# Softmax pass: the accumulation into the node sums is split into a scaling and an adding part, run two groups behind, with the tensor and vector stage orders rearranged

A Trainium2 kernel in raw Bass, reviewed for correctness before it was run.

## The reference

~~~python
import numpy as np
import jax
import jax.numpy as jnp
def _softmax(x, axis=-1):
    return jax.nn.softmax(x, axis=axis)
def _gelu(x):
    return jax.nn.gelu(x, approximate=True)
def _silu(x):
    return jax.nn.silu(x)
def _sigmoid(x):
    return jax.nn.sigmoid(x)
def _layernorm(x, axis=-1, eps=1e-05):
    m = jnp.mean(x, axis=axis, keepdims=True)
    v = jnp.var(x, axis=axis, keepdims=True)
    return (x - m) / jnp.sqrt(v + eps)
def _scatter_add(tgt, idx, src, axis=0):
    return tgt.at[idx].add(src)
def _segment_sum(src, seg, n):
    return jax.ops.segment_sum(src, seg, n)
kernel_name = 'mk_gnn_preln_d4_gnn_r8_73004a'
def setup_inputs(seed: int=0):
    np.random.seed(seed)
    _w = jnp.asarray
    def _rec_inputs():
        import jax
        import jax.numpy as jnp
        _gk = jax.random.key(seed)
        x = -8.776e-05 + 1 * jax.random.normal(jax.random.fold_in(_gk, 1), (5000, 128), jnp.float32)
        _s = jax.random.randint(jax.random.fold_in(_gk, 2), (40000,), 0, 5000, jnp.int32)
        _d = jax.random.randint(jax.random.fold_in(_gk, 3), (40000,), 0, 5000, jnp.int32)
        _loop = jnp.arange(5000, dtype=jnp.int32)
        src = jnp.concatenate([_s, _d, _loop])
        dst = jnp.concatenate([_d, _s, _loop])
        _o = jnp.argsort(dst, stable=True)
        src = src[_o]
        dst = dst[_o]
        return (x, src, dst)
    x, src, dst = _rec_inputs()
    def _L0_gnn_setup():
        import jax, jax.numpy as jnp
        import numpy as np
        N = 5000
        E = 80000
        F_IN = 128
        F_OUT = 128
        EPS = 1e-06
        key = jax.random.key(seed)
        k1, k2, k3, k4, k5 = jax.random.split(key, 5)
        x = jax.random.normal(k1, (N, F_IN), dtype=jnp.float32)
        row = jax.random.randint(k2, (E,), 0, N, dtype=jnp.int32)
        col = jax.random.randint(k3, (E,), 0, N, dtype=jnp.int32)
        W = jax.random.normal(k4, (F_OUT, F_IN), dtype=jnp.float32) * (1.0 / np.sqrt(F_IN))
        b = jax.random.normal(k5, (F_OUT,), dtype=jnp.float32) * 0.01
        return {'x': x, 'row': row, 'col': col, 'W': W, 'b': b}
    _L0_gnn_all = _L0_gnn_setup()
    _L0_gnn_in = {k: v for k, v in _L0_gnn_all.items() if k in ('W', 'b')}
    del _L0_gnn_all
    def _L1_gnn_setup():
        import jax, jax.numpy as jnp
        import numpy as np
        N_NODES = 6250
        N_EDGES = 100000
        D = 128
        key = jax.random.key(seed)
        ks = jax.random.split(key, 6)
        feat = jax.random.normal(ks[0], (N_NODES, D), dtype=jnp.float32)
        src = jax.random.randint(ks[1], (N_EDGES,), 0, N_NODES)
        dst = jax.random.randint(ks[2], (N_EDGES,), 0, N_NODES)
        W_edge = jax.random.normal(ks[3], (D, 2 * D), dtype=jnp.float32) * (1.0 / np.sqrt(2 * D))
        W_node = jax.random.normal(ks[4], (D, D), dtype=jnp.float32) * (1.0 / np.sqrt(D))
        b_node = jax.random.normal(ks[5], (D,), dtype=jnp.float32) * 0.01
        return {'feat': feat, 'src': src, 'dst': dst, 'W_edge': W_edge, 'W_node': W_node, 'b_node': b_node}
    _L1_gnn_all = _L1_gnn_setup()
    _L1_gnn_in = {k: v for k, v in _L1_gnn_all.items() if k in ('W_edge', 'W_node', 'b_node')}
    del _L1_gnn_all
    def _L2_gnn_setup():
        import jax, jax.numpy as jnp
        import numpy as np
        N_NODES = 6250
        HEADS = 16
        HEAD_DIM = 8
        IN_DIM = 128
        HID = HEADS * HEAD_DIM
        NEG_SLOPE = 0.2
        def _gat_conv(x, src, dst, W, a_src, a_dst, bias):
            N = x.shape[0]
            xh = (x @ W).reshape(N, HEADS, HEAD_DIM)
            al_s = jnp.einsum('nhc,hc->nh', xh, a_src)
            al_d = jnp.einsum('nhc,hc->nh', xh, a_dst)
            e = jax.nn.leaky_relu(al_s[src] + al_d[dst], NEG_SLOPE)
            m = jax.ops.segment_max(e, dst, num_segments=N)
            m = jnp.where(jnp.isfinite(m), m, 0.0)
            ex = jnp.exp(e - m[dst])
            denom = jax.ops.segment_sum(ex, dst, num_segments=N)
            alpha = ex / (denom[dst] + 1e-16)
            msg = xh[src] * alpha[:, :, None]
            out = jax.ops.segment_sum(msg, dst, num_segments=N)
            return out.reshape(N, HID) + bias
        key = jax.random.key(seed)
        ks = jax.random.split(key, 12)
        s = 1.0 / np.sqrt(IN_DIM)
        s2 = 1.0 / np.sqrt(HID)
        return {'x': jax.random.normal(ks[0], (N_NODES, IN_DIM), jnp.float32), 'edge_index': jax.random.randint(ks[1], (2, 100000), 0, N_NODES, jnp.int64), 'W1': jax.random.normal(ks[2], (IN_DIM, HID), jnp.float32) * s, 'a_src1': jax.random.normal(ks[3], (HEADS, HEAD_DIM), jnp.float32) * s, 'a_dst1': jax.random.normal(ks[4], (HEADS, HEAD_DIM), jnp.float32) * s, 'b1': jnp.zeros((HID,), jnp.float32), 'W2': jax.random.normal(ks[5], (HID, HID), jnp.float32) * s2, 'a_src2': jax.random.normal(ks[6], (HEADS, HEAD_DIM), jnp.float32) * s2, 'a_dst2': jax.random.normal(ks[7], (HEADS, HEAD_DIM), jnp.float32) * s2, 'b2': jnp.zeros((HID,), jnp.float32)}
    _L2_gnn_all = _L2_gnn_setup()
    _L2_gnn_in = {k: v for k, v in _L2_gnn_all.items() if k in ('W1', 'a_src1', 'a_dst1', 'b1', 'W2', 'a_src2', 'a_dst2', 'b2')}
    del _L2_gnn_all
    def _L3_gnn_setup():
        import jax, jax.numpy as jnp
        import numpy as np
        N = 6250
        E = 100000
        D_IN = 128
        HEADS = 2
        C = 64
        key = jax.random.key(seed)
        ks = jax.random.split(key, 10)
        scale = 1.0 / np.sqrt(D_IN)
        x = jax.random.normal(ks[0], (N, D_IN), dtype=jnp.float32)
        edge_index = jax.random.randint(ks[1], (2, E), 0, N, dtype=jnp.int64)
        Wq = jax.random.normal(ks[2], (D_IN, HEADS * C), dtype=jnp.float32) * scale
        Wk = jax.random.normal(ks[3], (D_IN, HEADS * C), dtype=jnp.float32) * scale
        Wv = jax.random.normal(ks[4], (D_IN, HEADS * C), dtype=jnp.float32) * scale
        Wskip = jax.random.normal(ks[5], (D_IN, HEADS * C), dtype=jnp.float32) * scale
        bq = jnp.zeros((HEADS * C,), dtype=jnp.float32)
        bk = jnp.zeros((HEADS * C,), dtype=jnp.float32)
        bv = jnp.zeros((HEADS * C,), dtype=jnp.float32)
        bskip = jnp.zeros((HEADS * C,), dtype=jnp.float32)
        return {'x': x, 'edge_index': edge_index, 'Wq': Wq, 'bq': bq, 'Wk': Wk, 'bk': bk, 'Wv': Wv, 'bv': bv, 'Wskip': Wskip, 'bskip': bskip}
    _L3_gnn_all = _L3_gnn_setup()
    _L3_gnn_in = {k: v for k, v in _L3_gnn_all.items() if k in ('Wq', 'bq', 'Wk', 'bk', 'Wv', 'bv', 'Wskip', 'bskip')}
    del _L3_gnn_all
    return {'x': x, 'src': src, 'dst': dst, 'L0_gnn_W': _L0_gnn_in['W'], 'L0_gnn_b': _L0_gnn_in['b'], 'L1_gnn_W_edge': _L1_gnn_in['W_edge'], 'L1_gnn_W_node': _L1_gnn_in['W_node'], 'L1_gnn_b_node': _L1_gnn_in['b_node'], 'L2_gnn_W1': _L2_gnn_in['W1'], 'L2_gnn_a_src1': _L2_gnn_in['a_src1'], 'L2_gnn_a_dst1': _L2_gnn_in['a_dst1'], 'L2_gnn_b1': _L2_gnn_in['b1'], 'L2_gnn_W2': _L2_gnn_in['W2'], 'L2_gnn_a_src2': _L2_gnn_in['a_src2'], 'L2_gnn_a_dst2': _L2_gnn_in['a_dst2'], 'L2_gnn_b2': _L2_gnn_in['b2'], 'L3_gnn_Wq': _L3_gnn_in['Wq'], 'L3_gnn_bq': _L3_gnn_in['bq'], 'L3_gnn_Wk': _L3_gnn_in['Wk'], 'L3_gnn_bk': _L3_gnn_in['bk'], 'L3_gnn_Wv': _L3_gnn_in['Wv'], 'L3_gnn_bv': _L3_gnn_in['bv'], 'L3_gnn_Wskip': _L3_gnn_in['Wskip'], 'L3_gnn_bskip': _L3_gnn_in['bskip']}
def reference(x, src, dst, L0_gnn_W, L0_gnn_b, L1_gnn_W_edge, L1_gnn_W_node, L1_gnn_b_node, L2_gnn_W1, L2_gnn_a_src1, L2_gnn_a_dst1, L2_gnn_b1, L2_gnn_W2, L2_gnn_a_src2, L2_gnn_a_dst2, L2_gnn_b2, L3_gnn_Wq, L3_gnn_bq, L3_gnn_Wk, L3_gnn_bk, L3_gnn_Wv, L3_gnn_bv, L3_gnn_Wskip, L3_gnn_bskip):
    import jax
    import jax.numpy as jnp
    def _L0_gnn_ref(x, row, col, W, b):
        import jax, jax.numpy as jnp
        import numpy as np
        N = 5000
        E = 80000
        F_IN = 128
        F_OUT = 128
        EPS = 1e-06
        neigh_sum = jax.ops.segment_sum(x[col], row, num_segments=N)
        deg = jax.ops.segment_sum(jnp.ones((row.shape[0],), x.dtype), row, num_segments=N)
        neighbor_mean = neigh_sum / (deg[:, None] + EPS)
        return neighbor_mean @ W.T + b
    def _L1_gnn_ref(feat, src, dst, W_edge, W_node, b_node):
        import jax, jax.numpy as jnp
        import numpy as np
        N_NODES = 6250
        N_EDGES = 100000
        D = 128
        N = feat.shape[0]
        eh = jnp.concatenate([feat[src], feat[dst]], axis=1) @ W_edge.T
        eh = jax.nn.relu(eh)
        s = jax.ops.segment_sum(eh, dst, num_segments=N)
        cnt = jax.ops.segment_sum(jnp.ones((dst.shape[0],), feat.dtype), dst, num_segments=N)[:, None]
        h = jnp.where(cnt > 0, s / jnp.maximum(cnt, 1.0), 0.0)
        return jax.nn.relu(h @ W_node.T + b_node)
    def _L2_gnn_ref(x, edge_index, W1, a_src1, a_dst1, b1, W2, a_src2, a_dst2, b2):
        import jax, jax.numpy as jnp
        import numpy as np
        N_NODES = 6250
        HEADS = 16
        HEAD_DIM = 8
        IN_DIM = 128
        HID = HEADS * HEAD_DIM
        NEG_SLOPE = 0.2
        def _gat_conv(x, src, dst, W, a_src, a_dst, bias):
            N = x.shape[0]
            xh = (x @ W).reshape(N, HEADS, HEAD_DIM)
            al_s = jnp.einsum('nhc,hc->nh', xh, a_src)
            al_d = jnp.einsum('nhc,hc->nh', xh, a_dst)
            e = jax.nn.leaky_relu(al_s[src] + al_d[dst], NEG_SLOPE)
            m = jax.ops.segment_max(e, dst, num_segments=N)
            m = jnp.where(jnp.isfinite(m), m, 0.0)
            ex = jnp.exp(e - m[dst])
            denom = jax.ops.segment_sum(ex, dst, num_segments=N)
            alpha = ex / (denom[dst] + 1e-16)
            msg = xh[src] * alpha[:, :, None]
            out = jax.ops.segment_sum(msg, dst, num_segments=N)
            return out.reshape(N, HID) + bias
        N = x.shape[0]
        loops = jnp.arange(N, dtype=edge_index.dtype)
        src = jnp.concatenate([edge_index[0], loops])
        dst = jnp.concatenate([edge_index[1], loops])
        h = jax.nn.elu(_gat_conv(x, src, dst, W1, a_src1, a_dst1, b1))
        h = _gat_conv(h, src, dst, W2, a_src2, a_dst2, b2)
        return h
    def _L3_gnn_ref(x, edge_index, Wq, bq, Wk, bk, Wv, bv, Wskip, bskip):
        import jax, jax.numpy as jnp
        import numpy as np
        N = 6250
        E = 100000
        D_IN = 128
        HEADS = 2
        C = 64
        n = x.shape[0]
        src, dst = (edge_index[0], edge_index[1])
        q = (x @ Wq + bq).reshape(n, HEADS, C)
        k = (x @ Wk + bk).reshape(n, HEADS, C)
        v = (x @ Wv + bv).reshape(n, HEADS, C)
        alpha = (q[dst] * k[src]).sum(-1) * (1.0 / np.sqrt(C)).astype(np.float32)
        m = jax.ops.segment_max(alpha, dst, num_segments=n)
        a = jnp.exp(alpha - m[dst])
        denom = jax.ops.segment_sum(a, dst, num_segments=n)
        agg = jax.ops.segment_sum(a[:, :, None] * v[src], dst, num_segments=n)
        agg = agg / jnp.maximum(denom, 1e-16)[:, :, None]
        out = agg.reshape(n, HEADS * C) + (x @ Wskip + bskip)
        return out
    edge_index = jnp.stack([src, dst])
    h = jnp.maximum(_layernorm(x, axis=-1), 0.0)
    x = x + _L0_gnn_ref(h, src, dst, L0_gnn_W, L0_gnn_b)
    h = jnp.maximum(_layernorm(x, axis=-1), 0.0)
    x = x + _L1_gnn_ref(h, src, dst, L1_gnn_W_edge, L1_gnn_W_node, L1_gnn_b_node)
    h = jnp.maximum(_layernorm(x, axis=-1), 0.0)
    x = x + _L2_gnn_ref(h, edge_index, L2_gnn_W1, L2_gnn_a_src1, L2_gnn_a_dst1, L2_gnn_b1, L2_gnn_W2, L2_gnn_a_src2, L2_gnn_a_dst2, L2_gnn_b2)
    h = jnp.maximum(_layernorm(x, axis=-1), 0.0)
    x = x + _L3_gnn_ref(h, edge_index, L3_gnn_Wq, L3_gnn_bq, L3_gnn_Wk, L3_gnn_bk, L3_gnn_Wv, L3_gnn_bv, L3_gnn_Wskip, L3_gnn_bskip)
    return x
_drawn_inputs = setup_inputs
def setup_inputs(seed=0):
    import zlib
    import numpy as np
    out = dict(_drawn_inputs(seed))
    spreads = {'L2_gnn_b1': (0.0, 0.1),
     'L2_gnn_b2': (0.0, 0.1),
     'L3_gnn_bq': (0.0, 0.8),
     'L3_gnn_bk': (0.0, 2.0),
     'L3_gnn_bv': (0.0, 0.1),
     'L3_gnn_bskip': (0.0, 0.1)}
    factors = {'L0_gnn_b': 5.805,
     'L1_gnn_b_node': 7.231,
     'L2_gnn_a_src1': 4.073,
     'L2_gnn_a_dst1': 32.59,
     'L2_gnn_a_src2': 45.053,
     'L2_gnn_a_dst2': 171.363}
    for name, (base, spread) in spreads.items():
        noise = np.random.default_rng([zlib.crc32(name.encode()), seed]).standard_normal(out[name].shape)
        drawn = base * np.exp(spread * noise) if base else spread * noise
        out[name] = jnp.asarray(drawn.astype(out[name].dtype))
    for name, factor in factors.items():
        out[name] = (out[name] * factor).astype(out[name].dtype)
    return out
~~~

## The kernel before

This version passed the check below.

Parts that the change does not touch are left out, as marked.

~~~python
from contextlib import ExitStack
import concourse.bass as bass
from concourse import mybir
F32 = mybir.dt.float32
BF16 = mybir.dt.bfloat16
I32 = mybir.dt.int32
ALU = mybir.AluOpType
ACT = mybir.ActivationFunctionType
AX = mybir.AxisListType
P = 128
G = 8
Q = 4
RING = 4
BIG = 1.0e30
LN_EPS = 1e-5
MEAN_EPS = 1e-6
SOFTMAX_EPS = 1e-16
class Signal:
    def __init__(self, sem, per=1, by=1):
        self.sem, self.per, self.by, self.base = sem, per, by, 0
    def done(self, ins):
        ins.then_inc(self.sem, self.by)
# ... lines 23 to 31 left out
def program(nc, x, src, dst, w0, b0, w_edge, w_node, b_node, w1, as1, ad1, b1, w2, as2, ad2, b2,
            wq, bq, wk, bk, wv, bv, wskip, bskip, out):
    N, D = x.shape
    E = src.shape[0]
    T = -(-E // P)
    NB = -(-N // P)
    NP = NB * P
    STEPS = T + NB - 1
    NG = -(-STEPS // G)
    SC = -(-(NG * G) // P)
    SP_ = SC * P
    QS = G // Q
    NGQ = -(-((STEPS + NB * (Q - 1)) // Q) // QS)
    SCQ = -(-(NGQ * G) // P)
    FULL, REST = N // P, N % P
    NBAT = NB // G
    HEADS1, HEADS3 = as1.shape[0], 2
    assert D == P and NB % G == 0 and REST and NG * G == STEPS and NG % RING == 0
    first_drams = {h: nc.dram_tensor(f"first_dram{h}", [SCQ * P * h, P], F32, kind="Internal").ap()
                   for h in (as1.shape[0], 2)}
    dst_pad = nc.dram_tensor("dst_pad", [(T + 1) * P], I32, kind="Internal").ap()
    src_pad = nc.dram_tensor("src_pad", [(T + 1) * P], I32, kind="Internal").ap()
    block_drams = [nc.dram_tensor(f"block_dram{k}", [c * P], I32, kind="Internal").ap() for k, c in enumerate((SC, SCQ))]
    tables = [nc.dram_tensor(f"table{i}", [NP, w], F32, kind="Internal").ap()
              for i, w in enumerate((D, D, D + HEADS1, D + HEADS1, 2 * D))]
    ctx = ExitStack()
    with ctx:
        def sb(name, shape, dt=F32):
            return ctx.enter_context(nc.sbuf_tensor(name, shape, dt))
        def sem(name):
            return ctx.enter_context(nc.semaphore(name))
        X = sb("X", [P, NB, D])
# ... lines 64 to 80 left out
        GT = sb("GT", [P, RING, G, 2 * D])
# ... lines 82 to 84 left out
        O = sb("O", [P, 2, G, P])
        Ob = sb("Ob", [P, RING, G, P], BF16)
        Ot = sb("Ot", [P, RING, G, P], BF16)
        V = sb("V", [P, 2, G, D + HEADS1])
# ... lines 89 to 107 left out
        R = GT[:, 0, :, :]
        st = sb("st", [P, 4, G * HEADS1])
        psT = ctx.enter_context(nc.psum_tensor("psT", [P, G, P], BF16))
        psD = ctx.enter_context(nc.psum_tensor("psD", [P, G, P], F32))
        psS = ctx.enter_context(nc.psum_tensor("psS", [P, 512], F32))
        psA = ctx.enter_context(nc.psum_tensor("psA", [P, G, 256], F32))
# ... lines 114 to 192 left out
        with nc.Block() as block:
# ... lines 194 to 219 left out
            def _(eng):
# ... lines 221 to 231 left out
                eng.affine_select(out=tri[:, :], in_=tri[:, :], compare_op=ALU.is_ge, fill=0.0,
                                  base=-1, pattern=[[1, NB]], channel_multiplier=-1).then_inc(c_sem, 1)
                eng.affine_select(out=hmask[:, :], in_=hmask[:, :], compare_op=ALU.is_ge, fill=0.0,
                                  base=0, pattern=[[-(D // HEADS1), HEADS1]],
# ... lines 236 to 262 left out
        ones_row = sb("ones_row", [1, P])
        def add(who, fn, n=1):
            st_.append((who, fn, n))
        def vec(fn, n=1):
            add("vector", lambda e, i: fn(e), n)
        def edge_column(e, k):
# ... lines 269 to 367 left out
        NQ = SCQ * P // Q
        add("sync_dma", lambda e, i: e.dma_start(
            blkq[:, :], block_drams[1].rearrange("(q j) -> q j", j=Q)[:, 0:1].rearrange("q o -> o q"),
            allow_slow_non_contiguous=True))
        vec(lambda e: e.tensor_copy(row[0][:, 0:NQ], blkq[:, :]))
        vec(lambda e: [e.memset(row[1][:, 0:1], 1.0),
                       e.tensor_tensor(row[1][:, 1:NQ], row[0][:, 1:NQ], row[0][:, 0:NQ - 1], ALU.not_equal)], 2)
        spread(row[1], NQ)
        vec(lambda e: e.tensor_scalar(fresh[:, :], vall[:, 0:NQ], -BIG, None, ALU.mult))
        WT0, WTE, WTN = wbuf[:, 0, 0:D], wbuf[:, 0, D:3 * D], wbuf[:, 0, 3 * D:4 * D]
        WG = [wbuf[:, 1, 0:D + 2 * HEADS1], wbuf[:, 1, 2 * D:3 * D + 2 * HEADS1]]
        WX = wbuf[:, 2, :]
        w1t, w2t = acc[:, 0, 0:D], acc[:, 1, 0:D]
        def turn_w(e, i):
            for k, slot in enumerate((W0, WEA, WEB, WN, W1R, W2R)):
                ins = e.transpose(psN[:, k, :], wraw[:, slot, :], ident[:, :])
            return ins
        add("tensor", turn_w)
        add("vector", lambda e, i: e.tensor_copy(wbuf[:, 0, :].rearrange("p (k f) -> p k f", f=D), psN[:, 0:4, :]))
        add("vector", lambda e, i: e.tensor_copy(acc[:, 0:2, 0:D], psN[:, 4:6, :]))
        def w_by_a(e, i):
            for k, wt in enumerate((w1t, w2t)):
                ins = e.matmul(psS[:, 64 * k:64 * k + 2 * HEADS1], wt,
                               adiag[:, 2 * k:2 * k + 2, :].rearrange("p a h -> p (a h)"), start=True, stop=True)
            return ins
        add("tensor", w_by_a)
        for k, slot in enumerate((W1R, W2R)):
            add("vector", lambda e, i, k=k: e.tensor_copy(WG[k][:, D:D + 2 * HEADS1], psS[:, 64 * k:64 * k + 2 * HEADS1]))
            add("vector", lambda e, i, k=k, slot=slot: e.tensor_copy(WG[k][:, 0:D], wraw[:, slot, :]))
        for k, slot in enumerate((WKR, WVR, WQR, WSR)):
            add("vector", lambda e, i, k=k, slot=slot: e.tensor_copy(WX[:, k * D:(k + 1) * D], wraw[:, slot, :]))
        add("vector", lambda e, i: e.memset(acc[:, :, :], 0.0))
        add("vector", lambda e, i: e.memset(GT[:, :, :, D:D + 1], 1.0))
        chain(st_)
        DH = D + HEADS1
# ... lines 403 to 405 left out
        def const(k, n):
            return consts[:, k:k + 1, :].to_broadcast([P, G, n])
        def wide(ap, n):
            return ap.unsqueeze(len(ap.shape)).to_broadcast([*ap.shape, n])
        def heads(ap, h):
# ... lines 411 to 416 left out
        def norm_stages():
            mean, var, dev = st[:, 0, 0:G], st[:, 1, 0:G], st[:, 2, 0:G]
            return [
                ("vector", lambda e, i: e.tensor_reduce(mean, at(X, i), AX.X, ALU.add)),
                ("vector", lambda e, i: e.tensor_scalar(mean, mean, 1.0 / D, None, ALU.mult)),
                ("vector", lambda e, i: e.tensor_tensor(Y[:, :, :], at(X, i), wide(mean, D), ALU.subtract)),
                ("scalar", lambda e, i: e.activation(Y2[:, :, :], Y[:, :, :], ACT.Square)),
                ("vector", lambda e, i: e.tensor_reduce(var, Y2[:, :, :], AX.X, ALU.add)),
                ("vector", lambda e, i: e.tensor_scalar(var, var, 1.0 / D, LN_EPS, ALU.mult, ALU.add)),
                ("scalar", lambda e, i: e.activation(dev, var, ACT.Sqrt)),
                ("vector", lambda e, i: e.reciprocal(var, dev)),
                ("vector", lambda e, i: e.scalar_tensor_tensor(
                    out=Y[:, :, :], in0=Y[:, :, :], scalar=0.0, in1=wide(var, D), op0=ALU.max, op1=ALU.mult)),
            ]
        def turn_stages():
            def turn_y(e, i):
                for g in range(G):
                    ins = e.transpose(psN[:, g, :], Y[:, g, :], ident[:, :])
                return ins
            return [("tensor", turn_y), ("scalar", lambda e, i: e.copy(YT[:, :, :], psN[:, :, :]))]
        def product(w):
            def mm(e, i):
                for g in range(G):
                    ins = e.matmul(psD[:, g, 0:w.shape[1]], YT[:, g, :], w, start=True, stop=True)
                return ins
            return ("tensor", mm)
        def plus_bias(to, k):
            return ("vector", lambda e, i: e.tensor_tensor(
# ... lines 445 to 456 left out
        def clear_acc():
            return ("vector", lambda e, i: e.tensor_copy(at(acc, i), const(0, DH)))
        def mean_stages(w, k, relu):
            out_ = [
                ("vector", lambda e, i: e.tensor_tensor(Y[:, :, :], at(acc, i)[:, :, 0:D], wide(st[:, 0, 0:G], D), ALU.mult)),
                clear_acc(), *turn_stages(), product(w), plus_bias(lambda i: Y[:, :, :], k),
            ]
# ... lines 464 to 467 left out
        def softmax_stages(h, op, eps):
            sums = lambda i: at(acc, i)[:, :, 0:D + h].rearrange("p g (h c) -> p g h c", h=h)
            c = D // h
            den = st[:, 0, 0:G * h].rearrange("p (g h) -> p g h", h=h)
            den4 = den.unsqueeze(3)
            return [
                ("vector", lambda e, i: e.tensor_scalar(den4, sums(i)[:, :, :, c:c + 1], eps, None, op)),
                ("vector", lambda e, i: e.reciprocal(den, den)),
                ("vector", lambda e, i: e.tensor_tensor(heads(Y[:, :, :], h), sums(i)[:, :, :, 0:c], wide(den, c), ALU.mult)),
            ]
        def gat_stages(wg):
            d0 = D + HEADS1
            s4 = lambda i: at(acc, i).rearrange("p g (h c) -> p g h c", h=HEADS1)
            c = D // HEADS1
            return [
# ... lines 483 to 489 left out
                ("vector", lambda e, i: e.scalar_tensor_tensor(
                    out=at(nodeM, i), in0=Y2[:, :, 0:HEADS1], scalar=0.2, in1=Y2[:, :, 0:HEADS1],
                    op0=ALU.mult, op1=ALU.max)),
                ("vector", lambda e, i: e.tensor_copy(at(acc, i), const(1, DH))),
                ("vector", lambda e, i: e.tensor_copy(s4(i)[:, :, :, 0:c], heads(R[:, :, 0:D], HEADS1))),
            ]
        signals = {}
        names = ("index", "staged", "onehot", "onehot32", "turned", "onehotT", "toedge", "prod", "head", "logit",
                 "logitT", "seg", "segT", "nmax", "pen", "tmax", "qmax", "drop", "resc", "lastmax1", "lastmax2", "newM1", "newM2", "maxedge", "below", "bound",
                 "weight", "values", "sums", "added")
        for n in names:
            signals[n] = Signal(sem(n))
        for n, per in (("lastmax", 2), ("mmax", 2 * QS), ("qscaled", QS), ("qadded", QS)):
            signals[n] = Signal(sem(n), per)
        ring_rows = [Signal(sem(f"rows{r}"), 1, 16 * G) for r in range(RING)]
        ring_first = [Signal(sem(f"first{r}"), 1, 16) for r in range(RING)]
        with nc.Block() as block:
            @block.gpsimd
            def _(eng):
                for sg in signals.values():
                    sg.base = RING * sg.per
                    eng.sem_inc(sg.sem, sg.base)
        def wait(name, eng, g, k=None):
            signals[name].wait(eng, g, k)
        used = set()
        def done(name, ins):
            used.add(name)
            signals[name].done(ins)
        def at_block(t, b, w):
            return t[:, bass.ds(b, 1), 0:w].rearrange("p o w -> p (o w)")
        def at_part(t, b, part):
            return t[:, bass.ds(b, 1), part, :].rearrange("p o w -> p (o w)")
        def table_ready(eng):
            eng.wait_ge(chain_sems["sync_dma"].sem, chain_sems["sync_dma"].base)
        reg_sets = {}
        def loaded(eng, which, table, g, n, most):
            if (eng.engine, which) not in reg_sets:
                reg_sets[eng.engine, which] = [eng.alloc_register(f"{which}_{j}") for j in range(n)]
            regs = reg_sets[eng.engine, which]
            eng.load(regs, table[0:1, bass.ds(g * n, n)])
            return [eng.snap(r, min_val=0, max_val=most) for r in regs]
        def over_groups(eng, n, turn, ahead=0):
            last = (n - ahead) // RING
            for k in range(RING):
                turn(0, k, k)
            with eng.Fori(1, last) as i:
                for k in range(RING):
                    turn(i, k, i * RING + k)
            for g in range(last * RING, n):
                turn(g // RING, g % RING, g)
        def next_of(i, k, n=1):
            return (i, k + n) if k + n < RING else (i + 1, k + n - RING)
        def previous(i, k):
            return (i, k - 1) if k else (i - 1, RING - 1)
        def there(g, n):
            return not isinstance(g, int) or g < n
        def fetch_rows(eng, table, k, g, release):
            wait(release, eng, g - RING)
            wait("index", eng, g)
            table_ready(eng)
            apart(eng)
            for j in range(G):
                eng.indirect_dma_start(
                    out=GT[:, k, j, 0:table.shape[1]], out_offset=None, in_=table,
                    in_offset=bass.IndirectOffsetOnAxis(ap=srcI[:, k, j:j + 1], axis=0),
                ).then_inc(ring_rows[k].sem, 16)
        def copy_index(eng, steps, i, k, g):
            if not (isinstance(i, int) and i == 0):
                ring_rows[k].wait(eng, i - 1)
            done("index", eng.copy(srcI[:, k, :], srcT[steps][:, bass.ds(g * G, G)]))
        def one_hot(eng, out_, steps, g):
            return eng.tensor_tensor(out_, iotab[:, :].unsqueeze(1).to_broadcast([P, G, P]),
                                     wide(slotT[steps][:, bass.ds(g * G, G)], P), ALU.is_equal)
        def run_pass(n, parts, pool_release, table, sync=None):
            ahead = {"AA": 2, "A": 1, "B": 0, "C": -1, "I": RING}
            def run(eng, own):
                look = max(ahead[what] for what, _ in own)
                for what, fn in sorted(own, key=lambda part: -ahead[part[0]]):
                    for g in range(ahead[what]):
                        fn(eng, g // RING, g % RING, g)
                def turn(i, k, g):
                    for what, fn in own:
                        n_ = ahead[what]
                        if n_ < 0:
                            if isinstance(g, int) and g == 0:
                                continue
                            ii, kk = previous(i, k)
                        elif n_ == RING:
                            ii, kk = i + 1, k
                        else:
                            ii, kk = next_of(i, k, n_)
                        if there(g + n_, n):
                            fn(eng, ii, kk, g + n_)
                over_groups(eng, n, turn, look)
                for what, fn in own:
                    if what == "C":
                        fn(eng, (n - 1) // RING, (n - 1) % RING, n - 1)
            with nc.Block() as block:
                @block.gpsimd
                def _(eng):
                    over_groups(eng, n, lambda i, k, g: fetch_rows(eng, table, k, g, pool_release))
                @block.sync
                def _(eng):
                    if sync:
                        over_groups(eng, n, lambda i, k, g: sync(eng, i, k, g))
                @block.scalar
                def _(eng):
                    run(eng, parts["scalar"])
                @block.tensor
                def _(eng):
                    run(eng, parts["tensor"])
                @block.vector
                def _(eng):
                    table_ready(eng)
                    run(eng, parts["vector"])
            for name in used:
                signals[name].close(n)
            used.clear()
            for k in range(RING):
                for r in (ring_rows, ring_first) if sync else (ring_rows,):
                    r[k].close(-(-(n - k) // RING))
        def sum_pass(kind, table):
            mlp = kind == "mlp"
            VW = D if mlp else D + 1
            dve_b = {}
            def act_A(eng, i, k, g):
                q = k % 2
                wait("onehot", eng, g)
                wait("sums", eng, g - 2)
                done("onehot32", eng.copy(O[:, q, :, :], Ob[:, q, :, :]))
                wait("turned", eng, g)
                wait("toedge", eng, g - 2)
                done("onehotT", eng.copy(Ot[:, q, :, :], psT[:, :, :]))
            def act_relu(eng, i, k, g):
                wait("prod", eng, g)
                wait("sums", eng, g - 2)
                done("values", eng.activation(V[:, k % 2, :, 0:D], prod[:, :, :], ACT.Relu))
            def pe_A(eng, i, k, g):
                q = k % 2
                wait("onehot", eng, g)
                wait("onehotT", eng, g - 1)
                for j in range(G):
                    ins = eng.transpose(psT[:, j, :], Ob[:, q, j, :], identb[:, :])
                done("turned", ins)
                b = loaded(eng, "blocks", blk, g, G, NB - 1)
                wait("onehotT", eng, g)
                wait("prod", eng, g - 1)
# ... lines 637 to 641 left out
            def pe_B(eng, i, k, g):
                q = k % 2
                if mlp:
                    wait("values", eng, g)
                else:
                    ring_rows[k].wait(eng, i)
                wait("onehot32", eng, g)
                wait("added", eng, g - 1)
                place = loaded(eng, "places", blk_rel, g, G, G - 1)
                for n in range(0, G, 2):
                    eng.matmul(psA[:, n:n + 2, 0:VW], zerob[0:1, 0:P], zerob[0:1, 0:2 * VW], start=True, stop=False,
                               skip_group_check=True)
                for j in range(G):
                    val = V[:, q, j, 0:VW] if mlp else GT[:, k, j, 0:VW]
                    to = psA[:, bass.ds(place[j], 1), 0:VW].rearrange("p o w -> p (o w)")
                    ins = eng.matmul(to, O[:, q, j, :], val, start=False, stop=j == G - 1, skip_group_check=True)
                done("sums", ins)
            def dve_A(eng, i, k, g):
                if mlp:
                    wait("turned", eng, g - 2)
                    wait("onehot32", eng, g - 2)
                    done("onehot", one_hot(eng, Ob[:, k % 2, :, :], 0, g))
                else:
                    wait("sums", eng, g - 2)
                    done("onehot32", one_hot(eng, O[:, k % 2, :, :], 0, g))
            def dve_prod(eng, i, k, g):
# ... lines 668 to 671 left out
            def dve_C(eng, i, k, g):
                b = loaded(eng, "blocks", blk, g, G, NB - 1)
                a = acc[:, bass.ds(b[0], G), 0:VW]
                wait("sums", eng, g)
                wait("added", eng, g - 1)
                done("added", eng.tensor_tensor(a, a, psA[:, :, 0:VW], ALU.add))
            index = ("I", lambda eng, i, k, g: copy_index(eng, 0, i, k, g))
            run_pass(NG, {
                "scalar": (("A", act_A), index, ("A", act_relu)) if mlp else (index,),
                "tensor": (("A", pe_A), ("B", pe_B)) if mlp else (("B", pe_B),),
                "vector": (("A", dve_A), ("C", dve_C), ("A", dve_prod)) if mlp else (("A", dve_A), ("C", dve_C)),
            }, "prod" if mlp else "sums", table)
        srcI = sb("srcI", [P, RING, G], I32)
        quantD = sb("quantD", [P, 2, QS, 3, D], BF16)
        quantZ = sb("quantZ", [P, 2, QS, HEADS1])
        quantF = sb("quantF", [P, 2, QS])
        def softmax_pass(kind, table, h):
            gat = kind == "gat"
            HG, C = h * G, D // h
            VW = D + h
            f0 = 0 if gat else D
            dw = h if gat else D
            flatA = psA[:, :, :].rearrange("p g w -> p (g w)")
            assert 4 * QS * 256 <= 1024 * 2
            logT, segR = flatA[0:HG, 1024:1024 + P], flatA[:, 1024 + P:1024 + P + HG]
            maxima = psS[:, 0:G * (h + 1)].rearrange("p (g w) -> p g w", g=G)
# ... lines 698 to 703 left out
            def stage(eng, i, k, g):
                q = k % 2
                b = loaded(eng, f"quanta{q}", blkq, g, QS, NB - 1)
                wait("toedge", eng, g - 2)
                wait("mmax", eng, g - 2)
                for u in range(QS):
                    eng.copy(quantD[:, q, u, :, 0:dw], (nodeD if gat else nodeQ)[:, bass.ds(b[u], 1), :, :]
                             .rearrange("p o k w -> p (o k) w"))
                    eng.copy(quantZ[:, q, u, 0:h], at_block(nodeM, b[u], h))
                done("staged", eng.copy(quantF[:, q, :], fresh[:, bass.ds(g * QS, QS)]))
            def act_turned(eng, i, k, g):
                wait("turned", eng, g)
                wait("maxedge", eng, g - RING)
                done("onehotT", eng.copy(Ot[:, k, :, :], psT[:, :, :]))
            def act_onehot32(eng, i, k, g):
                wait("onehot", eng, g)
                wait("sums", eng, g - 2)
                done("onehot32", eng.copy(O[:, k % 2, :, :], Ob[:, k, :, :]))
            def act_resc(eng, i, k, g):
                q = k % 2
                wait("drop", eng, g)
                wait("qadded", eng, g - 2)
                done("resc", eng.activation(resc[:, q, 0:QS, 0:h], diff[:, q, 0:QS, 0:h], ACT.Exp))
            def act_weight(eng, i, k, g):
                q = k % 2
                wait("bound", eng, g)
                wait("sums", eng, g - 2)
                v = V[:, q, :, 0:VW].rearrange("p g (h c) -> p g h c", h=h)
                done("weight", eng.activation(v[:, :, :, C:C + 1], by_head(below[:, q, 0:HG]).unsqueeze(3), ACT.Exp))
            def pe_turn(eng, i, k, g):
                wait("onehot", eng, g)
                wait("onehotT", eng, g - 1)
                for j in range(G):
                    ins = eng.transpose(psT[:, j, :], Ob[:, k, j, :], identb[:, :])
                done("turned", ins)
            def pe_toedge(eng, i, k, g):
                q = k % 2
                wait("staged", eng, g)
# ... lines 742 to 747 left out
                done("toedge", ins)
            def pe_logitT(eng, i, k, g):
                wait("logit", eng, g)
                wait("lastmax", eng, g - 1)
                done("logitT", eng.transpose(logT, lg[:, k % 2, 0:HG], ident[:, :]))
            def pe_segT(eng, i, k, g):
                wait("seg", eng, g)
                if HG < P:
                    apart(eng)
                done("segT", eng.transpose(segR, seg[0:HG, k % 2, :], ident[0:HG, 0:HG]))
            def pe_maxima(eng, i, k, g):
                q = k % 2
                wait("onehot", eng, g)
# ... lines 761 to 766 left out
                done("nmax", ins)
            def pe_maxedge(eng, i, k, g):
                q = k % 2
                wait("newM2", eng, g)
# ... lines 771 to 774 left out
                done("maxedge", ins)
            def pe_sums(eng, i, k, g):
                q = k % 2
                wait("values", eng, g)
                wait("onehot32", eng, g)
                wait("qadded", eng, g - 2)
                for j in range(G):
                    ins = eng.matmul(psA[:, q * QS + j // Q, 0:VW], O[:, q, j, :], V[:, q, j, 0:VW],
                                     start=j % Q == 0, stop=j % Q == Q - 1)
                done("sums", ins)
            def dve_onehot(eng, i, k, g):
                wait("nmax", eng, g - RING)
# ... lines 787 to 789 left out
            def dve_prod(eng, i, k, g):
                ring_rows[k].wait(eng, i)
                wait("toedge", eng, g)
                if gat:
                    done("prod", eng.tensor_tensor(by_head(lg2[:, 0:HG]), psD[:, :, 0:h], GT[:, k, :, D:D + h], ALU.add))
                else:
                    done("prod", eng.tensor_tensor(prod[:, :, :], psD[:, :, :], GT[:, k, :, 0:D], ALU.mult))
            def dve_logit(eng, i, k, g):
                q = k % 2
                wait("prod", eng, g)
                wait("below", eng, g - 2)
                if gat:
                    done("logit", eng.scalar_tensor_tensor(
                        out=lg[:, q, 0:HG], in0=lg2[:, 0:HG], scalar=0.2, in1=lg2[:, 0:HG],
                        op0=ALU.mult, op1=ALU.max))
                else:
                    done("logit", eng.tensor_reduce(
                        lg[:, q, 0:HG], prod[:, :, :].rearrange("p g (h c) -> p (g h) c", h=h), AX.X, ALU.add))
            def dve_seg(eng, i, k, g):
                wait("logitT", eng, g)
                ring_first[k].wait(eng, i)
                wait("segT", eng, g - 2)
                done("seg", eng.tensor_tensor_scan(seg[0:HG, k % 2, :], first[0:HG, k, :], logT, -BIG, ALU.add, ALU.max))
            def dve_lastmax(eng, i, k, g):
                q = k % 2
                wait("segT", eng, g)
                wait("nmax", eng, g - 2)
                last = lastT[:, bass.ds(g * G, G)]
                done("lastmax", eng.tensor_tensor(lastmax[:, q, :, 0:h], by_head(segR), wide(last, h), ALU.mult))
                done("lastmax", eng.tensor_copy(lastmax[:, q, :, h:h + 1], last.unsqueeze(2)))
                of, rest = lastmax[:, q, :, 0:h + 1], lastmax1[:, q, :, 0:h + 1]
# ... lines 821 to 824 left out
            def before(eng, i, k, g, u):
                q = k % 2
                if u:
                    wait("mmax", eng, g, 2 * u - 1)
                else:
                    wait("staged", eng, g)
                    wait("drop", eng, g - 2)
                    wait("mmax", eng, g - 1)
                last = newM[:, q, u - 1, 0:h] if u else newM[:, 1 - q, QS - 1, 0:h]
                done("mmax", eng.scalar_tensor_tensor(
                    out=oldM[:, q, u, 0:h], in0=last, scalar=quantF[:, q, u:u + 1], in1=quantZ[:, q, u, 0:h],
# ... lines 836 to 841 left out
                    wait("qmax", eng, g)
                done("mmax", eng.tensor_tensor(newM[:, q, u, 0:h], oldM[:, q, u, 0:h], qmax[:, q, u, 0:h], ALU.max))
            def dve_before(eng, i, k, g):
                before(eng, i, k, g, 0)
            def dve_pen(eng, i, k, g):
                wait("nmax", eng, g)
                done("pen", eng.tensor_scalar(pen[:, k % 2, :].unsqueeze(2), maxima[:, :, h:h + 1], BIG, -BIG,
                                              ALU.mult, ALU.add))
            def dve_tmax(eng, i, k, g):
                q = k % 2
                wait("pen", eng, g)
                done("tmax", eng.tensor_tensor(tmax[:, q, :, 0:h], maxima[:, :, 0:h], wide(pen[:, q, :], h), ALU.add))
            def dve_qmax(eng, i, k, g):
                q = k % 2
                wait("tmax", eng, g)
                done("qmax", eng.tensor_reduce(qmax[:, q, :, 0:h], tmax[:, q, :, 0:h].rearrange("p (u j) h -> p u h j", j=Q),
                                               AX.X, ALU.max))
            def dve_max(eng, i, k, g):
                q = k % 2
                after(eng, i, k, g, 0)
                for u in range(1, QS):
                    before(eng, i, k, g, u)
                    after(eng, i, k, g, u)
                wait("mmax", eng, g)
                of, rest = newM[:, q, :, 0:h], newM1[:, q, :, 0:h]
                done("newM1", eng.tensor_tensor(rest, of, top(of), ALU.subtract))
                wait("resc", eng, g - 2)
                done("drop", eng.tensor_tensor(diff[:, q, 0:QS, 0:h], oldM[:, q, 0:QS, 0:h], newM[:, q, :, 0:h],
                                               ALU.subtract))
                wait("newM1", eng, g)
                done("newM2", eng.tensor_tensor(newM2[:, q, :, 0:h], rest, top(rest), ALU.subtract))
            def dve_below(eng, i, k, g):
                q = k % 2
                wait("maxedge", eng, g)
                wait("weight", eng, g - 2)
                done("below", eng.tensor_tensor(by_head(below[:, q, 0:HG]), by_head(lg[:, q, 0:HG]), edge_max,
                                                ALU.subtract))
                wait("below", eng, g)
                done("bound", eng.tensor_scalar(below[:, q, 0:HG], below[:, q, 0:HG], 0.0, None, ALU.min))
            def dve_values(eng, i, k, g):
                wait("weight", eng, g)
                v = V[:, k % 2, :, 0:VW].rearrange("p g (h c) -> p g h c", h=h)
                done("values", eng.tensor_tensor(
                    v[:, :, :, 0:C], heads(GT[:, k, :, f0:f0 + D], h),
                    v[:, :, :, C:C + 1].to_broadcast([P, G, h, C]), ALU.mult))
            def dve_add(eng, i, k, g):
                q = k % 2
                b = loaded(eng, "quanta", blkq, g, QS, NB - 1)
                wait("sums", eng, g)
                wait("resc", eng, g)
                for u in range(QS):
                    a = at_block(acc, b[u], VW)
                    ah = a.rearrange("p (h c) -> p h c", h=h)
                    wait("qadded", eng, g if u else g - 1, u - 1 if u else None)
                    done("qscaled", eng.tensor_tensor(ah, ah, wide(resc[:, q, u, 0:h], C + 1), ALU.mult))
                    wait("qscaled", eng, g, u)
                    done("qadded", eng.tensor_tensor(a, a, psA[:, q * QS + u, 0:VW], ALU.add))
            index = ("I", lambda eng, i, k, g: copy_index(eng, 1, i, k, g))
            run_pass(NGQ, {
                "scalar": (index, ("B", act_resc), ("AA", act_turned), ("B", act_weight), ("AA", stage),
                           ("B", act_onehot32)),
                "tensor": (("B", pe_maxima), ("A", pe_toedge), ("AA", pe_turn), ("C", pe_sums), ("B", pe_maxedge),
                           ("A", pe_logitT), ("A", pe_segT)),
                "vector": (("AA", dve_onehot), ("B", dve_before), ("B", dve_pen), ("A", dve_prod), ("B", dve_tmax),
                           ("A", dve_logit), ("B", dve_qmax), ("B", dve_max), ("C", dve_add), ("A", dve_seg),
                           ("B", dve_below), ("B", dve_values), ("A", dve_lastmax)),
            }, "values", table, first_rows)
        T0, T1, T2, T3, T4 = tables
        node_phase(norm_stages(), T0, Y)
        sum_pass("sum", T0)
        recip = ("vector", lambda e, i: e.reciprocal(st[:, 0, 0:G], st[:, 1, 0:G]))
        node_phase([
            ("vector", lambda e, i: e.tensor_copy(at(deg, i), at(acc, i)[:, :, D:D + 1])),
            ("vector", lambda e, i: e.tensor_scalar(st[:, 1, 0:G].unsqueeze(2), at(deg, i), MEAN_EPS, None, ALU.add)),
            recip, *mean_stages(WT0, 0, False), *norm_stages(), *turn_stages(),
            product(WTE[:, 0:D]), ("scalar", lambda e, i: e.copy(R[:, :, 0:D], psD[:, :, :])),
            product(WTE[:, D:2 * D]), ("vector", lambda e, i: e.tensor_copy(Y2[:, :, :], psD[:, :, :])),
            *split_stages(Y2[:, :, :], lambda i: at(nodeQ, i)),
        ], T1, R)
        sum_pass("mlp", T1)
        node_phase([
            ("vector", lambda e, i: e.tensor_scalar(st[:, 1, 0:G].unsqueeze(2), at(deg, i), 1.0, None, ALU.max)),
            recip, *mean_stages(WTN, 1, True), *norm_stages(), *turn_stages(), *gat_stages(WG[0]),
        ], T2, R)
        softmax_pass("gat", T2, HEADS1)
        node_phase([
            *softmax_stages(HEADS1, ALU.add, SOFTMAX_EPS),
            ("vector", lambda e, i: e.tensor_tensor(Y[:, :, :], Y[:, :, :], bias[:, 2:3, :].to_broadcast([P, G, D]), ALU.add)),
            ("vector", lambda e, i: e.tensor_scalar(Y2[:, :, :], Y[:, :, :], 0.0, None, ALU.min)),
            ("scalar", lambda e, i: e.activation(Y2[:, :, :], Y2[:, :, :], ACT.Exp)),
            ("vector", lambda e, i: e.tensor_scalar(Y2[:, :, :], Y2[:, :, :], -1.0, None, ALU.add)),
            ("vector", lambda e, i: e.scalar_tensor_tensor(out=Y[:, :, :], in0=Y[:, :, :], scalar=0.0,
                                                           in1=Y2[:, :, :], op0=ALU.max, op1=ALU.add)),
            *turn_stages(), *gat_stages(WG[1]),
        ], T3, R)
        softmax_pass("gat", T3, HEADS1)
        node_phase([
            *softmax_stages(HEADS1, ALU.add, SOFTMAX_EPS),
            ("vector", lambda e, i: e.tensor_tensor(Y[:, :, :], Y[:, :, :], bias[:, 3:4, :].to_broadcast([P, G, D]), ALU.add)),
            x_plus(Y[:, :, :]), clear_acc(), ("vector", lambda e, i: e.tensor_copy(at(nodeM, i), const(2, HEADS1))),
            *norm_stages(), *turn_stages(),
            product(WX[:, 0:D]), plus_bias(lambda i: R[:, :, 0:D], 4),
            product(WX[:, D:2 * D]), plus_bias(lambda i: R[:, :, D:2 * D], 5),
            product(WX[:, 2 * D:3 * D]), plus_bias(lambda i: Y2[:, :, :], 6),
            ("vector", lambda e, i: e.tensor_scalar(Y2[:, :, :], Y2[:, :, :], float(D // HEADS3) ** -0.5, None, ALU.mult)),
            *split_stages(Y2[:, :, :], lambda i: at(nodeQ, i)),
            product(WX[:, 3 * D:4 * D]), plus_bias(lambda i: Y[:, :, :], 7), x_plus(Y[:, :, :]),
        ], T4, R)
        softmax_pass("dot", T4, HEADS3)
        node_phase([*softmax_stages(HEADS3, ALU.max, SOFTMAX_EPS), x_plus(Y[:, :, :])])
        chain([
# ... lines 953 to 959 left out
INPUTS = ["x", "src", "dst", "L0_gnn_W", "L0_gnn_b", "L1_gnn_W_edge", "L1_gnn_W_node", "L1_gnn_b_node",
# ... lines 961 to 963 left out
def kernel(**inputs):
# ... lines 965 to 969 left out
    for name in INPUTS:
        a = np.ascontiguousarray(inputs[name])
        arrays[f"in_{name}"] = a
        args.append(nc.dram_tensor(f"in_{name}", a.shape, mybir.dt.from_np(a.dtype), kind="ExternalInput").ap())
    shape = inputs["x"].shape
    out = nc.dram_tensor("out", shape, F32, kind="ExternalOutput").ap()
# ... lines 976 to 979 left out
~~~

## The change

The change takes the accumulator update off the vector engine's critical path in the three softmax passes. The old `dve_add` becomes `dve_scale`, which needs `resc`, and a later `dve_add`, which needs `sums`. Both run two groups behind through a new "CC" lag, so `pe_sums` can go last in the tensor engine's turn and other vector work fills the gaps. `previous` and the pass driver are generalised to lags deeper than one, with an epilogue that runs the groups left over.

~~~diff
--- before.py
+++ after.py
@@ -538,10 +538,10 @@
             for g in range(last * RING, n):
                 turn(g // RING, g % RING, g)
         def next_of(i, k, n=1):
             return (i, k + n) if k + n < RING else (i + 1, k + n - RING)
-        def previous(i, k):
-            return (i, k - 1) if k else (i - 1, RING - 1)
+        def previous(i, k, n=1):
+            return (i, k - n) if k >= n else (i - 1, k - n + RING)
         def there(g, n):
             return not isinstance(g, int) or g < n
         def fetch_rows(eng, table, k, g, release):
             wait(release, eng, g - RING)
@@ -560,9 +560,9 @@
         def one_hot(eng, out_, steps, g):
             return eng.tensor_tensor(out_, iotab[:, :].unsqueeze(1).to_broadcast([P, G, P]),
                                      wide(slotT[steps][:, bass.ds(g * G, G)], P), ALU.is_equal)
         def run_pass(n, parts, pool_release, table, sync=None):
-            ahead = {"AA": 2, "A": 1, "B": 0, "C": -1, "I": RING}
+            ahead = {"AA": 2, "A": 1, "B": 0, "C": -1, "CC": -2, "I": RING}
             def run(eng, own):
                 look = max(ahead[what] for what, _ in own)
                 for what, fn in sorted(own, key=lambda part: -ahead[part[0]]):
                     for g in range(ahead[what]):
@@ -570,21 +570,21 @@
                 def turn(i, k, g):
                     for what, fn in own:
                         n_ = ahead[what]
                         if n_ < 0:
-                            if isinstance(g, int) and g == 0:
+                            if isinstance(g, int) and g + n_ < 0:
                                 continue
-                            ii, kk = previous(i, k)
+                            ii, kk = previous(i, k, -n_)
                         elif n_ == RING:
                             ii, kk = i + 1, k
                         else:
                             ii, kk = next_of(i, k, n_)
                         if there(g + n_, n):
                             fn(eng, ii, kk, g + n_)
                 over_groups(eng, n, turn, look)
                 for what, fn in own:
-                    if what == "C":
-                        fn(eng, (n - 1) // RING, (n - 1) % RING, n - 1)
+                    for g in range(n + ahead[what], n):
+                        fn(eng, g // RING, g % RING, g)
             with nc.Block() as block:
                 @block.gpsimd
                 def _(eng):
                     over_groups(eng, n, lambda i, k, g: fetch_rows(eng, table, k, g, pool_release))
@@ -883,29 +883,36 @@
                 v = V[:, k % 2, :, 0:VW].rearrange("p g (h c) -> p g h c", h=h)
                 done("values", eng.tensor_tensor(
                     v[:, :, :, 0:C], heads(GT[:, k, :, f0:f0 + D], h),
                     v[:, :, :, C:C + 1].to_broadcast([P, G, h, C]), ALU.mult))
+            def scale_sums(eng, i, k, g, u):
+                a = at_block(acc, blocks[u], VW).rearrange("p (h c) -> p h c", h=h)
+                wait("resc", eng, g)
+                wait("qadded", eng, g if u else g - 1, u - 1 if u else None)
+                done("qscaled", eng.tensor_tensor(a, a, wide(resc[:, k % 2, u, 0:h], C + 1), ALU.mult))
+            def add_sums(eng, i, k, g, u):
+                a = at_block(acc, blocks[u], VW)
+                wait("sums", eng, g)
+                wait("qscaled", eng, g, u)
+                done("qadded", eng.tensor_tensor(a, a, psA[:, k % 2 * QS + u, 0:VW], ALU.add))
+            def dve_scale(eng, i, k, g):
+                blocks[:] = loaded(eng, "quanta", blkq, g, QS, NB - 1)
+                scale_sums(eng, i, k, g, 0)
             def dve_add(eng, i, k, g):
-                q = k % 2
-                b = loaded(eng, "quanta", blkq, g, QS, NB - 1)
-                wait("sums", eng, g)
-                wait("resc", eng, g)
-                for u in range(QS):
-                    a = at_block(acc, b[u], VW)
-                    ah = a.rearrange("p (h c) -> p h c", h=h)
-                    wait("qadded", eng, g if u else g - 1, u - 1 if u else None)
-                    done("qscaled", eng.tensor_tensor(ah, ah, wide(resc[:, q, u, 0:h], C + 1), ALU.mult))
-                    wait("qscaled", eng, g, u)
-                    done("qadded", eng.tensor_tensor(a, a, psA[:, q * QS + u, 0:VW], ALU.add))
+                add_sums(eng, i, k, g, 0)
+                for u in range(1, QS):
+                    scale_sums(eng, i, k, g, u)
+                    add_sums(eng, i, k, g, u)
+            blocks = []
             index = ("I", lambda eng, i, k, g: copy_index(eng, 1, i, k, g))
             run_pass(NGQ, {
                 "scalar": (index, ("B", act_resc), ("AA", act_turned), ("B", act_weight), ("AA", stage),
                            ("B", act_onehot32)),
-                "tensor": (("B", pe_maxima), ("A", pe_toedge), ("AA", pe_turn), ("C", pe_sums), ("B", pe_maxedge),
-                           ("A", pe_logitT), ("A", pe_segT)),
+                "tensor": (("B", pe_maxima), ("A", pe_toedge), ("AA", pe_turn), ("A", pe_logitT), ("B", pe_maxedge),
+                           ("A", pe_segT), ("C", pe_sums)),
                 "vector": (("AA", dve_onehot), ("B", dve_before), ("B", dve_pen), ("A", dve_prod), ("B", dve_tmax),
-                           ("A", dve_logit), ("B", dve_qmax), ("B", dve_max), ("C", dve_add), ("A", dve_seg),
-                           ("B", dve_below), ("B", dve_values), ("A", dve_lastmax)),
+                           ("A", dve_logit), ("B", dve_qmax), ("B", dve_max), ("CC", dve_scale), ("A", dve_seg),
+                           ("CC", dve_add), ("B", dve_below), ("A", dve_lastmax), ("B", dve_values)),
             }, "values", table, first_rows)
         T0, T1, T2, T3, T4 = tables
         node_phase(norm_stages(), T0, Y)
         sum_pass("sum", T0)
~~~

## The check

The check is the build for the chip, then a run in the instruction-level simulator with its race detector on. The run must end, and the outputs must be finite and agree with the reference within bounds. The ways it can end:

A. it passes
B. a data race: two accesses to the same memory (SBUF, PSUM or DRAM) that nothing orders, a PSUM bank conflict among them
C. a semaphore race: a wait that different increments can meet, or an increment or clear that is not ordered with a wait and can change what the wait sees
D. deadlock or hang: instructions wait on each other for ever, whether the build finds the cycle, the simulator stops, or the run times out
E. NaN or inf turns up in an output or on the way
F. wrong values: finite, but they differ from the reference by more than the check allows
G. a read of memory that was never written or still holds another tile's data, or an access out of bounds
H. the build refuses the kernel: no space, an operand or instruction that the hardware rules do not allow, or a check of the builder such as low-precision accumulation
I. the chip stops the program with an error

## The review, before the run

**Trip counts.** E is 85000, so T = 665, NB = 40, STEPS = 704 and NGQ = 103. The vector engine's look-ahead is 2, so `last` is 25: groups 0–3 are unrolled, 4–99 are in the loop, and 100–102 follow. Turn g runs "CC" for g-2, and `g + n_ < 0` skips turns 0 and 1. `previous(i, k, 2)` gives (i-1, 2) and (i-1, 3) for k = 0 and 1, which is right. After turn 102, groups 101 and 102 remain for "CC".

**Steady state, waits.**
- `dve_add(g-2)` waits for `sums(g-2)`, issued at the end of tensor turn g-1. That needs `values(g-2)`, `onehot32(g-2)` and `qadded(g-4)`, all from turn g-2.
- `act_resc(g)` waits for `qadded(g-2)`, now late in vector turn g. Everything before it there (`dve_seg(g+1)` through `pe_logitT(g+1)`) needs only scalar work of turn g-1. No cycle.
- `dve_below(g)` needs `maxedge(g)`, which follows `pe_logitT(g+1)`, whose `logit(g+1)` is earlier in the same vector turn. `pe_sums(g-1)` comes last and needs only turn g-1. No cycle.

**Buffers.**
- `psA`: each parity's two quanta fill one 2 KiB bank. `pe_sums` waits for `qadded(g-2)` before rewriting it, and `add_sums` waits for `sums`. Safe.
- `resc`: rewritten only after `qadded(g-2)`, which follows the read in `scale_sums`. `diff` is guarded by `resc(g-2)`. Safe.
- `V` and `O`: their writers wait for `sums(g-2)`. Safe.
- `logT` and `segR` share a bank. `pe_logitT` waits for `lastmax(g-1)` and `pe_segT` waits for `seg(g)`, so the new order adds no collision there.
- The edge-maximum bank is not shown. `pe_maxedge` still waits for `newM2(g)`, after the reads of `maxima`.
- `acc`: only the vector engine touches it in this pass, chained by `qscaled` and `qadded`.

**`blocks` across stages.** In a turn, `dve_scale` fills the list, `dve_seg` loads no registers, and `dve_add` reads the list. This is right only while scale and add of one group alternate.

**Epilogue: the place that deserves the least trust.** The driver now ends with

`for what, fn in own:` / `for g in range(n + ahead[what], n): fn(...)`

The stage loop is outside the group loop. With one lagging function at lag 1 the order did not matter. The vector list now has two functions at lag 2, so the program order is `dve_scale(101)`, `dve_scale(102)`, `dve_add(101)`, `dve_add(102)`.

`scale_sums` for u = 0 runs `wait("qadded", eng, g if u else g - 1, ...)`, so `dve_scale(102)` waits until group 101 is fully added. The increments of group 101 come from `dve_add(101)`, later on the same engine.

In numbers: `qadded` has per = 2 and base = 8. After groups 0–100 it stands at 8 + 202 = 210. `dve_scale(101)` needs 210 and passes. `dve_scale(102)` needs 212, and nothing else increments the semaphore.

The other engines can finish: `pe_sums(102)` and `act_resc(102)` need only `qadded(100)`. The vector engine never reaches the end of the block. This is an unsatisfiable semaphore wait, the first cause that the Trainium skill, "Debugging Trainium Hangs", lists for a kernel-level hang.

No line of code closes the suspicion. The old `dve_add` waited on the same signal in the same way, and `pe_sums` relies on that wait meaning the whole group is complete.

Without the wait the tail would still be wrong. `blocks` would hold group 102's indices when `dve_add(101)` runs, and scale and add would be out of order on a shared block.

**Other passes.** `sum_pass` has one "C" function, so its epilogue is still `range(n - 1, n)`. It runs before the first softmax pass and should complete. Shapes and dtypes are unchanged.

Chances: A 2%, B 3%, C 1%, D 91%, E 0.5%, F 1%, G 0.5%, H 1%, I 0%.

Forecast: D

## The result

The version deadlocked.

~~~text
DeadlockException: Deadlock detected!
simulate(): machine quiescent with 5 timeline(s) still parked — deadlock:
  core 0 I-10621: parked on SemWait { wait: SyncWait { sync_type: semaphore, id: 97, ant_name: Some("barrier_Pool_Activation_PE_DVE_SP_release"), wait_mode: sem_ge_imm, wait_value: Some(1), wait_reg: None }, receive_overhead_ns: 4 }
  core 0 I-10623: parked on SemWait { wait: SyncWait { sync_type: semaphore, id: 97, ant_name: Some("barrier_Pool_Activation_PE_DVE_SP_release"), wait_mode: sem_ge_imm, wait_value: Some(1), wait_reg: None }, receive_overhead_ns: 12 }
  core 0 I-10627: parked on SemWait { wait: SyncWait { sync_type: semaphore, id: 97, ant_name: Some("barrier_Pool_Activation_PE_DVE_SP_release"), wait_mode: sem_ge_imm, wait_value: Some(1), wait_reg: None }, receive_overhead_ns: 0 }
  core 0 I-10629: parked on SemWait { wait: SyncWait { sync_type: semaphore, id: 96, ant_name: Some("barrier_Pool_Activation_PE_DVE_SP_gather"), wait_mode: sem_ge_imm, wait_value: Some(4), wait_reg: None }, receive_overhead_ns: 8 }
  core 0 I-19334: parked on SemWait { wait: SyncWait { sync_type: semaphore, id: 139, ant_name: Some("qadded"), wait_mode: sem_ge_imm, wait_value: Some(212), wait_reg: None }, receive_overhead_ns: 11 }
  Core 0: DVE waits for an instruction of its own.
  The program has branches, so an instruction said to be still to come may never run.
  Core 0: DVE is stuck at I-19334 (FusedRegOps, just before kernel.py:891): qadded (Sem139) is 210 and must be >= 212. DVE I-10593 (TensorTensor, kernel.py:896) would add 1, but comes 3 instructions after this wait, on the same engine; 47 more instructions would add to it.
  Core 0: PE is stuck at I-10623 (EventSemaphore, just after kernel.py:782): barrier_Pool_Activation_PE_DVE_SP_release (Sem97) is 0 and must be >= 1. PL I-10630 (EventSemaphore) would add 4, but comes 1 instruction after I-10629, where PL is stuck; 7 more instructions would add to it.
  Core 0: SP is stuck at I-10627 (EventSemaphore, just after kernel.py:703): barrier_Pool_Activation_PE_DVE_SP_release (Sem97) is 0 and must be >= 1. PL I-10630 (EventSemaphore) would add 4, but comes 1 instruction after I-10629, where PL is stuck; 7 more instructions would add to it.
  Core 0: PL is stuck at I-10629 (EventSemaphore, just after kernel.py:552): barrier_Pool_Activation_PE_DVE_SP_gather (Sem96) is 3 and must be >= 4. DVE I-10624 (Drain, just after kernel.py:896) would add 1, but comes 16 instructions after I-19334, where DVE is stuck; 28 more instructions would add to it.
  ... the rest is left out
~~~

## The repair

A later version passed the same check. Against the failing version:

~~~diff
--- before.py
+++ after.py
@@ -575,21 +575,23 @@
                                 continue
                             ii, kk = previous(i, k, -n_)
                         elif n_ == RING:
                             ii, kk = i + 1, k
                         else:
                             ii, kk = next_of(i, k, n_)
                         if there(g + n_, n):
                             fn(eng, ii, kk, g + n_)
                 over_groups(eng, n, turn, look)
-                for what, fn in own:
-                    for g in range(n + ahead[what], n):
-                        fn(eng, g // RING, g % RING, g)
+                for end in range(n, n + 2):
+                    for what, fn in own:
+                        g = end + ahead[what]
+                        if g < n:
+                            fn(eng, g // RING, g % RING, g)
             with nc.Block() as block:
                 @block.gpsimd
                 def _(eng):
                     over_groups(eng, n, lambda i, k, g: fetch_rows(eng, table, k, g, pool_release))
                 @block.sync
                 def _(eng):
                     if sync:
                         over_groups(eng, n, lambda i, k, g: sync(eng, i, k, g))
                 @block.scalar
~~~

## Why

**The lines.** The failing driver drains lagging work with

`for what, fn in own:`
`    for g in range(n + ahead[what], n):`

The stage loop is outside and the group loop inside. The old driver ran one group per "C" function, and each engine had at most one such function, so the nesting did not matter. The change gives the vector engine two functions at lag 2, `("CC", dve_scale)` and `("CC", dve_add)`.

**The order.** The softmax passes have n = NGQ = 103. The regular turns end at turn 102, which runs "CC" for group 100. The drain then emits, on the vector engine: `dve_scale(101)`, `dve_scale(102)`, `dve_add(101)`, `dve_add(102)`.

**The arithmetic.** `qadded` has `per` = QS = 2 and starts at `RING * sg.per` = 8. Groups 0 to 100 bring it to 8 + 2 × 101 = 210.
- `dve_scale(101)` waits through `wait("qadded", eng, g if u else g - 1, ...)` for group 100, which is 210, and passes.
- `dve_scale(102)` waits for group 101, which is 212.
- The two increments of group 101 come from `dve_add(101)`. In code order the waiter, `dve_scale(102)`, stands before this holder on the same engine, so the vector engine waits for itself.

**The message.** It says "qadded (Sem139) is 210 and must be >= 212" and "DVE waits for an instruction of its own". Counted from the hunk header, line 891 is the `done("qscaled", ...)` of `scale_sums`, and line 896 is the `done("qadded", ...)` of `add_sums`. The tool puts the increment at 896 "3 instructions after this wait, on the same engine".

The other entries are consequences. The gather barrier "is 3 and must be >= 4" because the vector engine's drain comes after the stuck wait. PE and SP wait for the barrier's release. PE stopped just after line 782, the matmul of `pe_sums`, so its work for the pass had been issued.

**The repair.** It puts the turns outside and the stages inside: `for end in range(n, n + 2):`, then each stage with `g = end + ahead[what]` and `if g < n`.
- At end = 103 the vector engine runs `dve_scale(101)`, then `dve_add(101)`, which brings `qadded` to 212.
- At end = 104 it runs `dve_scale(102)` and `dve_add(102)`.
- On the tensor engine `pe_sums(102)` runs once, at end = 103. In `sum_pass` the "C" functions also run once, for n - 1. Stages whose `ahead` value is zero or more fail `g < n`.

This cures the fault, because the tail now has the stage order of the steady loop. It also keeps `blocks` right: `dve_scale` overwrites that list, so the failing order would have given `dve_add(101)` group 102's block indices. Dropping the wait would only have exposed that, and would have scaled before the previous add where groups share a block (not run).

The repaired version differs only in these lines and passes. The new `previous`, the `g + n_ < 0` test, the split into `scale_sums` and `add_sums`, and the reordered stage lists stay as they were, so none of them had to change; two dependent stages at lag 2 failed only together with the drain's nesting.

**Not settled.** The body of `Signal.wait` is left out; the target formula is inferred, and 210 and 212 fit it. The printed message does not name the softmax pass. All three use the same driver and count, so the first one reached, the "gat" pass over T2, should be the one. The repair's bound `n + 2` covers lags up to two; a deeper lag would lose groups (not run).

## On a chip

Yes, it would hang a chip too: the vector engine would wait in program order for a `qadded` increment that only its own later instruction gives. This rests on the code and on the Trainium skill, "Debugging Trainium Hangs", which lists an unsatisfiable semaphore wait as a cause of kernel hangs; no chip run is shown.

## The review in hindsight

The review named the fault and the letter. The deciding step was writing out the epilogue as a flat sequence, `dve_scale(101)`, `dve_scale(102)`, `dve_add(101)`, `dve_add(102)`, rather than accepting that each lagging function runs its leftover groups. It then put numbers on the wait of `dve_scale(102)`: 8 + 202 = 210 against 212. The tool reported exactly those values.

It also checked that the steady loop has no cycle, which confined the fault to the tail, and that "C" in `sum_pass` still drains one group. Its remark that `blocks` would hold the wrong indices in that order is a second consequence of the same nesting, and the repair removes it as well.

No real flaw shows against the run.

## What to carry to other kernels

When a software pipeline gains a deeper lag or a second lagging stage, write the drain out as a flat instruction list for each engine and compare its stage order with that of the steady loop. A drain that nests groups inside stages is harmless with one stage and one group, but can put a wait ahead of its own increment when two dependent stages share a lag. Count the semaphore at the last trips with real numbers, and check that state passed between stages, such as a list of block indices, still belongs to the same group there.
